# A change to a kernel

A Trainium2 kernel in raw Bass. Each change is traced through the code before it is run; then its result is given, and at the end why.

## The inputs

The reference program's inputs, by name, type and shape:

~~~text
x: float32 [2, 512, 128]
cond_1024: float32 [2, 128]
L0_cond_weight: float32 [128, 128]
L0_attn_w_qkv: float32 [384, 128]
L0_attn_w_out: float32 [128, 128]
L0_cond2_W_router: float32 [8, 256]
L0_cond2_router_bias: float32 [8]
L0_cond2_s_w1: float32 [2, 256, 128]
L0_cond2_s_w3: float32 [2, 256, 128]
L0_cond2_s_w2: float32 [2, 128, 256]
L0_cond2_r_w1: float32 [8, 128, 128]
L0_cond2_r_w2: float32 [8, 128, 128]
L0_ffn_W1: float32 [128, 32]
L0_ffn_b1: float32 [32]
L0_ffn_W2: float32 [32, 8]
L0_ffn_b2: float32 [8]
L0_ffn_Wa: float32 [8, 128, 512]
L0_ffn_Wb: float32 [8, 512, 128]
~~~

## The kernel

This version passes the check below. Parts that the changes do not touch are left out, as marked.

~~~python
import numpy as np
from contextlib import ExitStack
import concourse.bass as bass
from concourse import mybir
ALU = mybir.AluOpType
ACT = mybir.ActivationFunctionType
AX = mybir.AxisListType
F32 = mybir.dt.float32
F32R = mybir.dt.float32r
BF16 = mybir.dt.bfloat16
U32 = mybir.dt.uint32
P = 128
B, S, D = 2, 512, 128
NT = B * S
H, HD = 16, 8
HG = 4
NG = H // HG
GROUPS = B * NG
KB = S // P
VC = 2 * HD
PARTS = 3
TOP = HG * PARTS * HD
ROWS = TOP + 2 * HG
BUFS = 3
STU = 6
BIG = -1.0e30
BANK = 512
EXPERTS, SHARED, HID_S, HID_R = 8, 2, 256, 128
# ... lines 29 to 33 left out
MX_LIST = [(n, u) for n in range(GROUPS) for u in range(len(MX_UNITS[n]))]
# ... lines 35 to 45 left out
BY_PE = 1
# ... lines 47 to 49 left out
for _n in range(GROUPS):
    ST_ORDER += [("exp", _n, _u) for _u in range(STU)]
# ... lines 52 to 58 left out
for _n in range(GROUPS):
    RING_ORDER += [("max", *_u) for _i in range(LAY_AT) for _u in max_units(_n, _i)]
    RING_ORDER += [("lay", _n + 1)] if _n + 1 < GROUPS else []
# ... lines 62 to 64 left out
AT = {
# ... lines 66 to 76 left out
    "exp 1": [11],
# ... lines 78 to 96 left out
LAG = 3
ZSLOTS = 4
UP_COLS = SHARED * 2 * HID_S + EXPERTS * HID_R
DN_COLS = (SH_UNITS + EXPERTS) * D
C_ID, C_MASK, C_HEAD, C_END = 0, 128, 256, 256 + HG
S2 = S // 2
# ... lines 103 to 109 stand in the diff
def due(name, i):
    return [k for k, at_ in enumerate(AT[name]) if at_ == i]
def program(nc, io, scratch, out):
    ctx = ExitStack()
    with ctx:
        def sb(name, shape, dt=F32):
# ... lines 116 to 118 left out
        psum = ctx.enter_context(nc.psum_tensor("psum", [P, 8, BANK], F32))
        ST, PV, QM = psum[:, 2:6, :], psum[:, 6, :], psum[:, 7, :]
        OUT, MISC = psum[:, 7, :], psum[:, 6, :]
# ... lines 122 to 128 left out
        small = sb("small", [P, W_END])
# ... lines 130 to 135 left out
        stacked = sb("stacked", [P, 2 * GROUPS, S], F32R)
        v_all = sb("v_all", [P, (GROUPS * KB * HG + 1) * VC])
        q_pad = [sb(f"q_pad{s}", [P, HG, S], F32R) for s in range(2)]
        k_two = [sb(f"k_pad{s}", [P, HG, S], F32R) for s in range(2)]
        row_max = [sb(f"row_max{s}", [P, KB, HG]) for s in range(2)]
        max_pad = [sb(f"max_pad{s}", [P, KB, P], BF16) for s in range(2)]
        probs = [sb(f"probs{s}", [P, 3, HG, BANK]) for s in range(2)]
# ... lines 143 to 145 left out
        sums = sb("sums", [P, B, S // HD])
        x1 = sb("x1", [P, NT])
        raw = sb("raw", [P, UP_COLS + DN_COLS])
        up_hi = sb("up_hi", [P, UP_COLS], F32R)
        up_lo = sb("up_lo", [P, UP_COLS], F32R)
        dn_hi = sb("dn_hi", [P, DN_COLS], F32R)
# ... lines 152 to 157 stand in the diff
        consts, pattern, w_cond_sq = p0[:, 0:C_END], p0[:, 11 * BANK:12 * BANK], p1[:, 10, 0:D]
        w_mod = p1[:, 0, 0:B * D].rearrange("p (b o) -> p b o", b=B)
        turns = raw[:, 0:2 * S].rearrange("p (h t c) -> p h t c", h=2, t=2)
        w_qk = raw[:, 2 * S:2 * S + 4 * D].rearrange("p (i t d) -> p i t d", i=2, t=2)
        w_v = raw[:, 2 * S + 4 * D:2 * S + 5 * D]
        w_cond = raw[:, 2 * S + 5 * D:2 * S + 6 * D]
        at = 2 * S + 6 * D
# ... lines 165 to 170 left out
        flat = [t[:].rearrange("p c j k -> p (c j) k") for t in probs]
# ... lines 172 to 174 left out
        x1_hi, x1_lo = stacked[:, 0:2, :], stacked[:, 2:4, :]
        x2_hi, x2_lo = stacked[:, 4:6, :], stacked[:, 6:8, :]
        zone_w = [stacked[:, 8:12, :], stacked[:, 12:16, :], k_two[0][:], k_two[1][:]]
# ... lines 178 to 216 left out
            _, b, w = UNITS[i]
            return zw_all[:, b, w // ZM:w // ZM + 1]
        def sum_of(i):
            return MISC if UNITS[i][:2] == ("zone", 1) else OUT
        zw_all = sb("zw_all", [P, B, TOPZ])
# ... lines 222 to 228 stand in the diff
            ld_sele sele_zero sele_ready gates_zero logits expneg gate_step gate_ready gateT_full gateT_copied
            up_full act_done silu_done h_ready hi_done lo_done down_done x2_ready x2_hi_ready x2_lo_ready
            x12_ready z_hid z_tanh z_logit z_step z_diff z_exp z_w z_bc z_all a_hi b_hi a_lo b_lo y_ready stored_y
            euler_ready""".split()
# ... lines 233 to 239 stand in the diff
         ld_sele, sele_zero, sele_ready, gates_zero, logits, expneg, gate_step, gate_ready, gateT_full, gateT_copied,
         up_full, act_done, silu_done, h_ready, hi_done, lo_done, down_done, x2_ready, x2_hi_ready, x2_lo_ready,
         x12_ready, z_hid, z_tanh, z_logit, z_step, z_diff, z_exp, z_w, z_bc, z_all, a_hi, b_hi, a_lo, b_lo, y_ready,
         stored_y, euler_ready) = (sems[n] for n in names)
        q_padded = [sem(f"q_padded{s}") for s in range(2)]
        k_padded = [[sem(f"k_padded{s}{x}") for x in "ab"] for s in range(BUFS)]
        ones_rows = [sem(f"ones_rows{s}") for s in range(BUFS)]
        spilled_1 = [sem(f"spilled_1{x}") for x in "qk"]
        spilled = [sem(f"spilled_{x}") for x in "qk"]
        ld_stack = {n: [sem(f"ld_stack{x}{n}") for x in "qk"] for n in range(BY_PE, GROUPS)}
# ... lines 250 to 260 left out
        def dn_col(kind, i):
            return i * D if kind == "shared" else (SH_UNITS + i) * D
# ... lines 263 to 279 left out
        laid_all = scratch[GROUPS + 1:].rearrange("n p t -> (n p) t")
        def laid_row(n, i):
            return (i * (GROUPS - BY_PE) + n - BY_PE) * TOP
        ones_dram = laid_all[laid_row(GROUPS, 1):laid_row(GROUPS, 1) + 2 * HG * HG, :]
        def laid(n, i):
            return laid_all[laid_row(n, i):laid_row(n, i) + TOP, :]
        def laid_parts(first, last, i):
            at = laid_row(first, i)
            return laid_all[at:at + (last - first) * TOP, :].rearrange("(x r) t -> x r t", r=PARTS)
        def spill(queue, first, last, i, done):
# ... lines 290 to 293 left out
            queue.wait_ge(hi_ready, 4 * b + (i + 1 if b else 3 + i))
            queue.dma_start(parts[:, hi, :], f32_of(qk_hi[q, i, :]).unsqueeze(1).broadcast_to(
                [32 * (last - first), 2, S])).then_inc(done[i], 16)
            queue.wait_ge(lo_ready, 4 * b + (i + 1 if b else 3 + i))
            queue.dma_start(parts[:, lo, :], f32_of(qk_lo[q, i, :])).then_inc(done[i], 16)
        def head_rows(j):
            return slice(j * PARTS * HD, (j + 1) * PARTS * HD)
        def slot_of(*item):
            return 2 * (ST_ORDER.index(item) % 2)
# ... lines 303 to 305 left out
        def _(sp):
            sp.dma_start(cond[:], io["condT"]).then_inc(ld_cond, 16)
            sp.dma_start(xT[:, 0:S2], io["xT"][:, 0:S2]).then_inc(ld_xa, 16)
            sp.dma_start(xT[:, S2:S], io["xT"][:, S2:S]).then_inc(ld_xb, 16)
            sp.dma_start(turns[:, 0, :, :], io["rotary"][:, 0:S].rearrange("p (t c) -> p t c", t=2)).then_inc(ld_rota, 16)
            sp.dma_start(pattern, io["pattern"]).then_inc(ld_sel, 16)
            sp.dma_start(turns[:, 1, :, :], io["rotary"][:, S:2 * S].rearrange("p (t c) -> p t c", t=2)).then_inc(ld_rotb, 16)
            sp.dma_start(xT[:, cols(1)], io["xT"][:, cols(1)]).then_inc(ld_x1, 16)
            sp.dma_start(consts, io["consts"]).then_inc(ld_const, 16)
            sp.wait_ge(causal_zero, 1)
            sp.dma_start(causal[:, S - P:S], io["consts"][:, C_MASK:C_HEAD]).then_inc(ld_const, 16)
            def pad_q(n):
# ... lines 318 to 320 left out
                for j in range(HG):
                    q = head_rows(j)
                    sp.dma_start(f32_of(q_pad[s][q, j, :]), laid(n, 0)[q, :]).then_inc(q_padded[s], 16)
            def pad_k(n, pairs=(0, 1)):
                s = n % BUFS
                if n >= BUFS:
                    sp.wait_ge(st_full, (n - 2) * STU)
                for h2 in pairs:
                    if n < BY_PE:
# ... lines 330 to 337 stand in the diff
            def load_k(n):
                sp.dma_start(f32_of(stacked[0:TOP, n, :]), laid(n, 1)).then_inc(ld_stack[n][1], 16)
            def load_q(n):
                if n >= BUFS:
                    sp.wait_ge(st_full, (n - 2) * STU)
                sp.dma_start(f32_of(q_mov[n % BUFS][0:TOP, :]), laid(n, 0)).then_inc(ld_stack[n][0], 16)
# ... lines 344 to 346 left out
            def load_experts(k):
                c = slice(k * S, (k + 1) * S)
                if k == 0:
                    sp.wait_ge(v_ready, B)
                    sp.wait_ge(roped_ready, 6)
                sp.dma_start(raw[:, c], io["experts"][:, c]).then_inc(ld_raw[k], 16)
            def gather(b):
# ... lines 354 to 358 left out
                sp.dma_start(sums[0:rows, b, :], heads[:, HD, :].rearrange("h (c t) -> h c t", c=HD)
# ... lines 360 to 363 left out
                sp.dma_start(packed_out[0:rows, :], heads[:, 0:HD, :]).then_inc(packed, 16)
            def spread_inverse(b):
                rows = EARLY if b else P
                heads = rows // HD
                inverse = scratch[GROUPS][b * H:b * H + heads, :]
                sp.wait_ge(inv_ready, b + 1)
                sp.dma_start(inverse.rearrange("h (c t) -> (h c) t", c=HD), sums[0:rows, b, :]).then_inc(inv_stored, 16)
                sp.wait_ge(inv_stored, 16 * (b + 1))
                sp.dma_start(packed_sum[0:rows, :], inverse.unsqueeze(1).broadcast_to([heads, HD, S])
                             ).then_inc(packed, 16)
            sp.dma_start(ones_dram, io["ones"]).then_inc(ones_out, 16)
            sp.wait_ge(ones_out, 16)
            for s in range(BUFS):
# ... lines 377 to 379 left out
            sp.wait_ge(pads_zero, 1)
            pad_k(0, (0,))
            sp.wait_ge(spilled_1[0], 16 * SPILLS)
            sp.wait_ge(q1_zero, 1)
# ... lines 384 to 388 left out
            load_q(1)
            sp.wait_ge(spilled[1], 16 * SPILLS)
            load_k(2)
            sp.wait_ge(spilled[0], 16 * SPILLS)
            pad_q(2)
            sp.wait_ge(pads_zero, 2)
            pad_k(1)
            sp.wait_ge(k2_zero, 1)
            load_q(2)
            pad_k(2)
            sp.dma_start(small[:], io["small"]).then_inc(ld_small, 16)
            sp.dma_start(gate_rows[:], io["sel_e"]).then_inc(ld_sele, 16)
            for n in range(GROUPS):
                if n == 1:
                    for written in spilled:
                        sp.wait_ge(written, 2 * 16 * SPILLS)
                if n + 3 < GROUPS:
                    load_k(n + 3)
                    pad_q(n + 3)
                if n == 0:
                    spill(sp, NG, GROUPS, 0, spilled)
                if n + 3 < GROUPS:
                    pad_k(n + 3)
                    load_q(n + 3)
                if n == 0:
                    spill(sp, NG, GROUPS, 1, spilled)
                if n == NG:
                    spread_inverse(0)
                if n < GROUPS - 1:
# ... lines 418 to 424 left out
            sp.wait_ge(pv_full, GROUPS)
            for lo in range(0, ZONES, 4):
                sp.dma_start(zone_a[:, lo:lo + 4, :],
                             io["L0_ffn_Wa"][lo:lo + 4].rearrange("e p f -> p e f")).then_inc(ld_zones, 16)
                sp.dma_start(zone_b[:, lo:lo + 4, :].rearrange("p e (m d) -> p e m d", m=ZM),
                             io["L0_ffn_Wb"][lo:lo + 4].rearrange("e (m p) d -> p e m d", p=P)).then_inc(ld_zones, 16)
# ... lines 431 to 435 left out
        def _(pool):
            G = nc.gpsimd
            G.memset(max_pad[0][:], 0.0).then_inc(pads_early, 1)
            G.memset(f32_of(sel[:, 0, :, :]), 0.0).then_inc(sel_zero, 1)
            G.memset(dexp[:], -0.5).then_inc(exp_set, 1)
            G.memset(causal[:, 0:S - P], 0.0).then_inc(causal_zero, 1)
            pool.wait_ge(ld_cond, 32)
            G.tensor_tensor(w_cond_sq, w_cond, w_cond, ALU.mult).then_inc(sq_ready, 1)
            pool.wait_ge(exp_set, 1)
            pool.wait_ge(dvar_ready, 1)
            G.tensor_tensor(dinv[:], dvar[:], dexp[:], ALU.pow).then_inc(dinv_ready, 1)
            G.memset(f32_of(k_pad[0][0:TOP]), 0.0).then_inc(pads_zero, 1)
            pool.wait_ge(lo_ready, 4)
            G.memset(v_all[:], 1.0).then_inc(v_ones, 1)
            G.memset(f32_of(k_pad[1][0:TOP]), 0.0).then_inc(pads_zero, 1)
# ... lines 451 to 456 stand in the diff
                if k == UP_COLS // S:
                    for written in spilled:
                        pool.wait_ge(written, 2 * 16 * SPILLS)
                G.tensor_tensor(lo[:, c:c + S], raw[:, at_:at_ + S], f32_of(hi[:, c:c + S]),
                                ALU.subtract).then_inc(w_lo, 1)
            def turn(i):
                pool.wait_ge(pj_copied, i + 1)
                if i == 0:
                    pool.wait_ge(m_ready, 1)
                for t, o in enumerate((rope_c[i], rope_s[i])):
                    G.tensor_tensor(o.rearrange("p (h c) -> p h c", h=2),
                                    unrot[:, 2 * i + t, :].rearrange("p (h c) -> p h c", h=2),
                                    turns[:, :, t, :], ALU.mult).then_inc(rope_ready, 1)
# ... lines 470 to 475 stand in the diff
                for c in range(3):
                    pool.wait_ge(exp_done, STU * n + 2 * c + 2)
                    if c == 1 and n + 1 < GROUPS:
                        pool.wait_ge(m_ready, n + 2)
                    for o in ((0,) if c < 2 else (0, 2 * P)):
                        tri = probs[n % 2][:, c, :, o:o + P]
# ... lines 482 to 491 stand in the diff
                        for written in spilled:
                            pool.wait_ge(written, 16 * SPILLS)
                        G.tensor_tensor(qk_lo[:, c - 1, :], roped[:, c - 1, :], f32_of(qk_hi[:, c - 1, :]),
                                        ALU.subtract).then_inc(lo_ready, 1)
                    if c and (n, 2 * c - 2) in SPLITS:
                        split_low(SPLITS[n, 2 * c - 2])
                if n == NG:
                    pool.wait_ge(rep_ready, 2 * BY_PE + 2)
                    G.memset(f32_of(sel_e), 0.0).then_inc(sele_zero, 1)
                if n == GROUPS - 2:
                    for b in range(B):
                        pool.wait_ge(mx_full, len(MX_LIST))
                        G.memset(f32_of(gates_t[b]), 0.0).then_inc(gates_zero, 1)
            for i in LO_POOL:
                if i == EXP_UNITS:
                    pool.wait_ge(x1_hi_ready, B)
                    G.tensor_tensor(x1_lo[:, 1, :], x1[:, cols(1)], f32_of(x1_hi[:, 1, :]),
# ... lines 509 to 514 left out
                G.tensor_tensor(h_lo[i % RING], hidden[i % RING], f32_of(h_hi[i % RING]),
                                ALU.subtract).then_inc(lo_done, 1)
            for b in range(B):
                pool.wait_ge(x1_ready, b + 1)
                pool.wait_ge(x2_ready, b + 1)
                G.tensor_tensor(x12[:, b, :], x1[:, cols(b)], x2[:, b, :], ALU.add).then_inc(x12_ready, 1)
# ... lines 521 to 523 left out
                G.tensor_tensor(zexp[:, b, :], euler[0:1, 0, 0:TOPZ], zdiff[:, b, :], ALU.pow).then_inc(z_exp, 1)
                for k in range(TOPZ):
                    z = b * TOPZ + k
                    w = zone_w[z % ZSLOTS]
                    zone = G.value_load(zidx[0:1, b, k:k + 1], min_val=0, max_val=ZONES - 1)
                    pool.wait_ge(a_hi, z + 1)
                    G.tensor_tensor(w[:, 1, :], zone_a[:, bass.ds(zone, 1), :], f32_of(w[:, 0, :]),
                                    ALU.subtract).then_inc(a_lo, 1)
                    G.tensor_copy(w[:, 2, :], zone_b[:, bass.ds(zone, 1), :]).then_inc(b_hi, 1)
                    pool.wait_ge(b_hi, z + 1)
                    G.tensor_tensor(w[:, 3, :], zone_b[:, bass.ds(zone, 1), :], f32_of(w[:, 2, :]),
                                    ALU.subtract).then_inc(b_lo, 1)
        @block.vector
        def _(dve):
            V = nc.vector
            V.memset(f32_of(q_pad[1][0:TOP]), 0.0).then_inc(q1_zero, 1)
            dve.wait_ge(ld_cond, 32)
            V.tensor_scalar(ys[:], cond[:], float(np.float32(1.0) / np.sqrt(np.float32(D))), None,
                            ALU.mult).then_inc(ys_ready, 1)
            dve.wait_ge(ys_ready, 1)
            V.tensor_tensor(ys_sq[:], ys[:], ys[:], ALU.mult).then_inc(ys_ready, 1)
            for b in range(B):
                V.tensor_scalar(w_mod[:, b, :], w_cond, ys[:, b:b + 1], None, ALU.mult).then_inc(mod_ready, 1)
            dve.wait_ge(dsum_ready, 1)
            V.tensor_scalar(dvar[:], QM[:, 0:B], 1e-8, None, ALU.add).then_inc(dvar_ready, 1)
            dve.wait_ge(dinv_ready, 1)
            dve.wait_ge(cond_ready, 1)
            V.tensor_scalar(xc[:, 0, 0:S2], first_cond(0), dinv[:, 0:1], None, ALU.mult).then_inc(xc_ready[0], 1)
            def half(h):
                return slice(h * S2, (h + 1) * S2)
            def rotate(i, h):
                dve.wait_ge(qk_ready, 2 * h + i + 1)
                V.tensor_tensor(rope_t[i][h], first_turn(i, h), turns[:, h, :, :],
                                ALU.mult).then_inc(rope_ready, 1)
            def add_turned(i, h):
                dve.wait_ge(rope_ready, 2 * h + i + 1)
                V.tensor_tensor(roped[:, i, half(h)], rope_t[i][h][:, 0, :], rope_t[i][h][:, 1, :],
                                ALU.add).then_inc(roped_ready, 1)
            def take_low(i, h):
                dve.wait_ge(hi_ready, 2 * h + i + 1)
                V.tensor_tensor(qk_lo[:, i, half(h)], roped[:, i, half(h)], f32_of(qk_hi[:, i, half(h)]),
                                ALU.subtract).then_inc(lo_ready, 1)
            def reduce_max(n, u):
                s = n % 2
                dve.wait_ge(mx_full, units_to(n, u + 1))
                for j, qb, o in MX_UNITS[n][u]:
                    width = P * (qb + 1)
                    scores = ring("max", n, u)[:, o:o + width]
                    last = V.tensor_tensor_reduce(scores, scores,
# ... lines 573 to 575 left out
            def place_max(n):
# ... lines 577 to 582 left out
                V.tensor_scalar(max_rows[s][:, :, :, 0], row_max[s][:], -1.0, None, ALU.mult).then_inc(mhi_ready, 1)
                dve.wait_ge(mhi_ready, n + 1)
                V.scalar_tensor_tensor(max_rows[s][:, :, :, 1], row_max[s][:], -1.0, max_rows[s][:, :, :, 0],
                                       ALU.mult, ALU.subtract).then_inc(m_ready, 1)
# ... lines 587 to 590 left out
            def normalise(b):
                rows = EARLY if b else P
                dve.wait_ge(packed, 32 * (b + 1))
                V.tensor_tensor(packed_out[0:rows, :], packed_out[0:rows, :], packed_sum[0:rows, :],
                                ALU.mult).then_inc(onorm_ready, 1)
            def invert_last():
# ... lines 597 to 599 left out
                V.tensor_copy(inv_last[:], inv_few[:].rearrange("p (t j) -> p t j", t=KB).unsqueeze(3).broadcast_to(
                    [P, KB, HG, 32])).then_inc(last_inv, 1)
            def normalise_last():
                dve.wait_ge(spread_full, 1)
                V.tensor_tensor(o_sb[1][:], o_sb[1][:], MISC, ALU.mult).then_inc(last_norm, 1)
            def residual(b):
                dve.wait_ge(proj_ready, b + 1)
                bank = ring("out", 0) if b == 0 else MISC
                V.tensor_tensor(x1[:, cols(b)], bank, xT[:, cols(b)], ALU.add).then_inc(x1_ready, 1)
# ... lines 609 to 668 left out
            def weigh_zones(b):
# ... lines 670 to 672 left out
                V.tensor_scalar(zw[:, b, :], zexp[:, b, :], zinv[:, b:b + 1], None, ALU.mult).then_inc(z_w, 1)
# ... lines 674 to 677 left out
            def finish_hidden(i):
# ... lines 679 to 687 left out
                if kind == "shared":
                    if i:
                        dve.wait_ge(h_ready, i)
                    V.scalar_tensor_tensor(silu, act_out[r], 1.0, pair[:, 0, :], ALU.add,
                                           ALU.mult).then_inc(silu_done, 1)
                    n_silu[0] += 1
                    dve.wait_ge(silu_done, n_silu[0])
                    V.tensor_tensor(hidden_of(i), silu, pair[:, 1, :], ALU.mult).then_inc(h_ready, 1)
                else:
                    V.tensor_tensor(hidden_of(i), act_out[r], pair[:, 1, :], ALU.mult).then_inc(h_ready, 1)
# ... lines 698 to 738 left out
            dve.wait_ge(ld_small, 16)
            dve.wait_ge(mx_reduced, len(MX_LIST))
            for b in range(B):
                V.tensor_copy(temb[:, b, :], cond[:, b:b + 1].broadcast_to([P, P])).then_inc(temb_ready, 1)
# ... lines 743 to 775 left out
        def _(act):
            A = nc.scalar
            act.dma_start(w_cond, io["L0_cond_weight"]).then_inc(ld_cond, 16)
            act.dma_start(w_qk[:, 0, :, :], io["w_all"][:, 0:2 * D].rearrange("p (t d) -> p t d", t=2)).then_inc(ld_wq, 16)
            act.dma_start(w_qk[:, 1, :, :], io["w_all"][:, 2 * D:4 * D].rearrange("p (t d) -> p t d", t=2)).then_inc(ld_wk, 16)
            act.dma_start(w_v, io["w_all"][:, 4 * D:5 * D]).then_inc(ld_wv, 16)
            act.wait_ge(q1_zero, 1)
            A.copy(k_pad[2][0:TOP], f32_of(q_pad[1][0:TOP])).then_inc(k2_zero, 1)
            def take_sel():
                q = slice(0, 32)
                act.wait_ge(sel_zero, 1)
                act.wait_ge(ld_sel, 16)
                A.copy(sel[q, 0, :, :], pattern[q, :].rearrange("p (t m) -> p t m", t=4)).then_inc(sel_ready, 1)
            def half(h):
                return slice(h * S2, (h + 1) * S2)
            def take_hi_half(i, h):
                act.wait_ge(roped_ready, 2 * h + i + 1)
                A.copy(qk_hi[:, i, half(h)], roped[:, i, half(h)]).then_inc(hi_ready, 1)
            def take_hi(i):
                act.wait_ge(roped_ready, 4 + i + 1)
                act.wait_ge(rep_ready, 2 * BY_PE + 2)
                for written in spilled:
                    act.wait_ge(written, 16 * SPILLS)
                A.copy(qk_hi[:, i, :], roped[:, i, :]).then_inc(hi_ready, 1)
            def place_q0(j, h):
# ... lines 801 to 803 left out
                A.activation(q_pad[0][0:TOP, j, half(h)], first_stack(0, h)[0:TOP, :], ACT.Identity,
                             scale=consts[0:TOP, C_HEAD + j:C_HEAD + j + 1]).then_inc(q0_placed, 1)
            def copy_k0(h):
                act.wait_ge(rep_ready, 2 * h + 2)
                A.copy(stacked[0:TOP, 0, half(h)], first_stack(1, h)[0:TOP, :]).then_inc(rep_copied, 1)
            def copy_q0(h):
                act.wait_ge(rep_ready, 2 * h + 1)
                A.copy(q_mov[0][0:TOP, half(h)], first_stack(0, h)[0:TOP, :]).then_inc(rep_copied, 1)
            def modulated(b, o, bank):
                act.wait_ge(cond_ready, 2 + b)
                act.wait_ge(dinv_ready, 1)
                A.activation(o, bank, ACT.Identity, scale=dinv[:, b:b + 1]).then_inc(xc_ready[1 + b], 1)
            def copy_v(b):
                act.wait_ge(v_ready, b + 1)
                if b == 0:
                    act.wait_ge(v_ones, 1)
                v_cols = v_all[:, 0:GROUPS * KB * HG * VC].rearrange("p (n k j c) -> p n k j c", n=GROUPS, k=KB, j=HG)
                for kb in range(KB):
                    A.copy(v_cols[:, b * NG:(b + 1) * NG, kb, :, 0:HD],
                           ring("v", b)[:, kb * P:(kb + 1) * P].rearrange("p (g j d) -> p g j d", g=NG, j=HG)
                           ).then_inc(v_copied, 1)
            def copy_projection(i):
                act.wait_ge(qk_ready, 4 + i + 1)
                at_ = slot_of("project", i)
                A.copy(unrot[:, 2 * i:2 * i + 2, :], ST[:, at_:at_ + 2, :]).then_inc(pj_copied, 1)
            def exp(n, u):
                s = n % 2
                c, h2 = divmod(u, 2)
                act.wait_ge(st_full, STU * n + u + 1)
                if n >= 2 and u == 0:
# ... lines 834 to 843 stand in the diff
            def copy_pv(n):
                act.wait_ge(pv_full, n + 1)
                if n >= 2:
                    act.wait_ge(stored[n % 2], 16 * (n // 2))
                A.copy(o_sb[n % 2][:], PV).then_inc(pv_copied, 1)
            def x1_high(b):
                act.wait_ge(x1_ready, b + 1)
                A.copy(x1_hi[:, b, :], x1[:, cols(b)]).then_inc(x1_hi_ready, 1)
            def activate(i):
# ... lines 853 to 862 left out
                if kind == "shared":
                    func, scale = ACT.Tanh, 0.5
                elif kind == "routed":
                    func, scale = ACT.Gelu, 1.0
                else:
                    func, scale = ACT.Gelu_apprx_tanh, 1.0
                o = hidden_of(i) if kind == "zone" else act_out[r]
                A.activation(o, pair_of(i)[:, 0, :], func, scale=scale).then_inc(act_done, 1)
            def hidden_hi(i):
# ... lines 872 to 879 left out
                if UNITS[i][0] == "zone":
                    if UNITS[i][2] == 0:
                        act.wait_ge(z_all, UNITS[i][1] + 1)
                    A.activation(h_hi[r], hidden_of(i), ACT.Identity, scale=weight_of(i)).then_inc(hi_done, 1)
                else:
                    A.copy(h_hi[r], hidden_of(i)).then_inc(hi_done, 1)
            def gates_t_copy(b):
                act.wait_ge(gateT_full, b + 1)
                act.wait_ge(gates_zero, B)
                A.copy(gates_t[b][0:2 * EXPERTS, :], psum[0:2 * EXPERTS, 7 - b, :]).then_inc(gateT_copied, 1)
            def finish_experts(b):
                act.wait_ge(down_done, EXP_UNITS * (b + 1))
                A.activation(x2[:, b, :], OUT, ACT.Identity, scale=1.0 / 16.0,
                             accum_out=pooled[:, b:b + 1]).then_inc(x2_ready, 1)
                act.wait_ge(x2_ready, b + 1)
                A.copy(x2_hi[:, b, :], x2[:, b, :]).then_inc(x2_hi_ready, 1)
            def zone_a_high(z):
                b, k = divmod(z, TOPZ)
                act.wait_ge(z_diff, b + 1)
                zone = A.value_load(zidx[0:1, b, k:k + 1], min_val=0, max_val=ZONES - 1)
# ... lines 900 to 903 left out
                A.copy(zone_w[z % ZSLOTS][:, 0, :], zone_a[:, bass.ds(zone, 1), :]).then_inc(a_hi, 1)
            def router_tanh(b):
                act.wait_ge(z_hid, b + 1)
                A.activation(hid[:, b:b + 1], MISC[0:RH, 64:65], ACT.Tanh, scale=1.0 / S,
                             bias=small[0:RH, W_B1:W_B1 + 1]).then_inc(z_tanh, 1)
            def exp_of_minus_logits(b):
                act.wait_ge(logits, b + 1)
                bank = (ring("route", 0) if b == 0 else MISC)[:, 0:KB * EXPERTS]
                A.activation(e_neg[b], bank.rearrange("p (t e) -> p t e", t=KB), ACT.Exp,
                             scale=-1.0).then_inc(expneg, 1)
            def split_high(k):
                hi, lo, c, at_ = chunks[k]
# ... lines 916 to 919 left out
                A.copy(hi[:, c:c + S], raw[:, at_:at_ + S]).then_inc(w_hi, 1)
# ... lines 921 to 936 left out
            A.copy(ident_r[:], consts[:, C_ID:C_MASK]).then_inc(const_ready, 1)
# ... lines 938 to 999 left out
        def _(pe):
# ... lines 1001 to 1015 left out
            def modulate():
                pe.wait_ge(mod_ready, 2)
                pe.wait_ge(ld_x1, 16)
                pe.wait_ge(rope_ready, 1)
                T.matmul(psum[:, 2, :], w_mod[:, 1, :], xT[:, cols(1)], start=True, stop=True).then_inc(cond_ready, 1)
            def wait_slot(*item):
                k = ST_ORDER.index(item)
                if k < 2:
                    pe.wait_ge(q0_placed, 2 * HG)
                    pe.wait_ge(rep_copied, 4)
                    return
                kind, n, *u = ST_ORDER[k - 2]
                if kind == "exp":
                    pe.wait_ge(exp_done, STU * n + u[0] + 1)
                else:
                    pe.wait_ge(pj_copied, n + 1)
            def wait_ring(*item):
                k = RING_ORDER.index(item)
                if k < len(RING_BANKS):
                    if k == 1:
                        pe.wait_ge(xc_ready[1], 1)
                    elif k == 2:
                        pe.wait_ge(rep_copied, 1)
# ... lines 1039 to 1042 left out
                elif kind == "v":
                    pe.wait_ge(v_copied, KB * (n + 1))
                else:
                    pe.wait_ge(qm_copied, n + 1)
            def project_half(i, h):
# ... lines 1048 to 1052 left out
                last.then_inc(qk_ready, 1)
            def project(i):
                pe.wait_ge(xc_ready[2], 1)
                if i == 0:
                    pe.wait_ge(rope_ready, 2)
                    at_ = 0
                else:
                    wait_slot("project", i)
                    at_ = slot_of("project", i)
                for t in range(2):
                    last = T.matmul(ST[:, at_ + t, :], w_qk[:, i, t, :], xc[:, 1, :], start=True, stop=True)
                last.then_inc(qk_ready, 1)
            def project_v(b):
# ... lines 1066 to 1073 left out
                last.then_inc(v_ready, 1)
            def stack_half(i, h):
                pe.wait_ge(sel_ready, 1)
                pe.wait_ge(lo_ready, 2 * h + i + 1)
# ... lines 1078 to 1080 left out
                else:
                    pe.wait_ge(rope_ready, i + 1)
                bank = first_stack(i, h)
                half = slice(h * S2, (h + 1) * S2)
                T.matmul(bank, sel[:, 0, 2 * i, :], qk_hi[:, i, half], start=True, stop=False)
                T.matmul(bank, sel[:, 0, 2 * i + 1, :], qk_lo[:, i, half], start=False, stop=True).then_inc(rep_ready, 1)
            def scores_for_max(n, u):
                s = n % 2
                pieces = MX_UNITS[n][u]
                if n == 0:
                    if u < 2 * HG:
                        pe.wait_ge(q0_placed, u + 1)
                    if u in (0, HG):
                        pe.wait_ge(rep_copied, 1 + u // HG)
                elif u == 0:
                    pe.wait_ge(q_padded[s], 16 * HG * ((n + 1) // 2))
                    pe.wait_ge(ld_stack[n][1], 16)
                wait_ring("max", n, u)
                bank = ring("max", n, u)
                if len(pieces) == HG:
                    pe.wait_ge(ld_stack[n][0], 16)
                    for padded in k_padded[n % BUFS]:
                        pe.wait_ge(padded, 32 * (n // BUFS + 1))
                    last = T.matmul(bank.rearrange("p (j k) -> p j k", j=HG), q_mov[n % BUFS][0:TOP, 0:P],
                                    k_pad[n % BUFS][0:TOP, :, 0:P], start=True, stop=True)
                else:
                    for j, qb, o in pieces:
                        width = max(2 * P, P * (qb + 1))
                        last = T.matmul(bank[:, o:o + width], q_pad[s][0:TOP, j, qb * P:(qb + 1) * P],
                                        stacked[0:TOP, n, 0:width], start=True, stop=True)
# ... lines 1111 to 1120 left out
            def scores_for_exp(n, u):
                s = n % BUFS
                c, h2 = divmod(u, 2)
                if u == 0:
                    pe.wait_ge(qm_copied, n + 1)
                    if n == 0:
                        pe.wait_ge(rep_copied, 4)
                    else:
                        pe.wait_ge(ld_stack[n][0], 16)
                    if n < BUFS:
                        pe.wait_ge(ones_rows[s], 16)
# ... lines 1132 to 1148 stand in the diff
                pe.wait_ge(masked, 3 * n + c + 1)
                if kb == 0 and lo == 0:
                    pe.wait_ge(v_copied, KB * (n // NG + 1))
                    if n:
                        pe.wait_ge(pv_copied, n)
                    else:
                        pe.wait_ge(xc_ready[2], 1)
                o = lo - kb * P + (2 * P if kb == 3 else 0)
                for j in range(HG):
                    v0 = ((n * KB + kb) * HG + j) * VC
                    last = T.matmul(PV[32 * j:32 * j + 32, lo:hi], v_all[:, v0:v0 + 32],
                                    probs[n % 2][:, c, j, o:o + hi - lo], start=(kb == 0 and lo == 0),
                                    stop=(kb == KB - 1), skip_group_check=True)
                if kb == KB - 1:
                    last.then_inc(pv_full, 1)
# ... lines 1164 to 1186 left out
            def project_out(b):
                pe.wait_ge(onorm_ready, b + 1)
                pe.wait_ge(ld_small, 16)
                if b == 0:
                    wait_ring("out", 0)
                    T.matmul(ring("out", 0), small[:, W_OUT:W_OUT + D], packed_out[:],
                             start=True, stop=True).then_inc(proj_ready, 1)
                else:
                    pe.wait_ge(last_norm, 1)
                    T.matmul(MISC, small[0:EARLY, W_OUT:W_OUT + D], packed_out[0:EARLY, :], start=True, stop=False)
                    T.matmul(MISC, small[:, W_LAST:W_LAST + D], o_sb[1][:], start=False,
                             stop=True).then_inc(proj_ready, 1)
            def turn_sums():
                pe.wait_ge(pv_copied, GROUPS)
                for t in range(KB):
                    last = T.matmul(MISC[:, t * HG:(t + 1) * HG], o_sb[1][:, t * P:(t + 1) * P],
                                    small[:, W_SPREAD:W_SPREAD + HG], start=True, stop=True)
# ... lines 1204 to 1210 left out
            def route_experts(b):
# ... lines 1212 to 1215 left out
                bank = ring("route", 0) if b == 0 else MISC
                T.matmul(bank[:, 0:KB * EXPERTS], temb[:, b, :], small[:, W_RT:W_RB], start=True, stop=True)
# ... lines 1218 to 1226 left out
            def up(i):
# ... lines 1228 to 1232 left out
                elif i < RING:
                    pe.wait_ge(exp_done, GROUPS * STU)
# ... lines 1235 to 1268 left out
            def down(i):
# ... lines 1270 to 1274 left out
                if first:
                    if i == 0:
                        pe.wait_ge(gateT_copied, 1)
                    elif kind == "shared":
                        pe.wait_ge(x2_ready, b)
                    elif b == 0:
# ... lines 1281 to 1289 left out
                else:
                    c = dn_col(kind, w)
                    hi, lo = dn_hi[:, c:c + D], dn_lo[:, c:c + D]
                three(sum_of(i), hi, lo, h_hi[r], h_lo[r], first, final).then_inc(down_done, 1)
            def transpose_gates(b):
                pe.wait_ge(gate_ready, b + 1)
                if b == 0:
                    pe.wait_ge(qm_copied, GROUPS)
# ... lines 1298 to 1302 left out
            def zone_hidden(b):
# ... lines 1304 to 1308 left out
                T.matmul(MISC[0:RH, 64:65], small[:, W_Z1:W_Z1 + RH], pooled[:, b:b + 1],
                         start=True, stop=True).then_inc(z_hid, 1)
            def zone_logits(b):
                pe.wait_ge(z_tanh, b + 1)
                T.matmul(MISC[0:1, 72:80], hid[:, b:b + 1], small[0:RH, W_Z2:W_Z2 + ZONES],
# ... lines 1314 to 1317 left out
            for n in range(GROUPS):
                def maximum(i):
                    for unit in max_units(n, i):
                        scores_for_max(*unit)
                scores_for_exp(n, 0)
                maximum(0)
                scores_for_exp(n, 1)
                maximum(1)
                maximum(2)
# ... lines 1327 to 1340 stand in the diff
                weigh_v(n, 0, 0, S)
                maximum(7)
                if n + 1 < GROUPS:
                    lay_max_under_q(n + 1)
                if n == 0:
                    project_v(1)
                maximum(8)
                scores_for_exp(n, 5)
                if n == GROUPS - 1:
                    route_experts(0)
                maximum(9)
                maximum(10)
            up(0)
            weigh_v(GROUPS - 1, 1, P, S)
            weigh_v(GROUPS - 1, 2, 2 * P, S)
            weigh_v(GROUPS - 1, 3, 3 * P, S)
# ... lines 1357 to 1377 left out
def host_constants():
    pattern = np.zeros((4, 32, P), np.float32)
    for j in range(HG):
        for d in range(HD):
            src = j * HD + d
            for t, parts in enumerate(((0, 1), (2,), (0, 2), (1,))):
                for r in parts:
                    pattern[t, src, (j * HD + d) * PARTS + r] = 1.0
    consts = np.zeros((P, C_END), np.float32)
    consts[:, C_ID:C_MASK] = np.eye(P, dtype=np.float32)
    k, q = np.mgrid[0:P, 0:P]
    consts[:, C_MASK:C_HEAD] = np.where(k > q, np.float32(BIG), np.float32(0.0)).T
    consts[0:TOP, C_HEAD:C_END] = np.arange(TOP)[:, None] // (PARTS * HD) == np.arange(HG)[None, :]
    sel_e = np.zeros((2 * EXPERTS, EXPERTS * P), np.float32)
    for e in range(EXPERTS):
        sel_e[[e, EXPERTS + e], e * P:(e + 1) * P] = 1.0
    half = HD // 2
    inv = (1.0 / np.power(np.float32(10000.0), np.arange(half, dtype=np.float32) / np.float32(half))).astype(np.float32)
    ang = (np.arange(S, dtype=np.float32)[:, None] * inv[None, :]).astype(np.float64)
    cos = np.cos(ang).astype(np.float32).T
    sin = np.sin(ang).astype(np.float32).T
    cos = np.tile(np.concatenate([cos, cos]), (H, 1))
    sin = np.tile(np.concatenate([-sin, sin]), (H, 1))
    half_ = [np.concatenate([cos[:, c], sin[:, c]], axis=1) for c in (slice(0, S2), slice(S2, S))]
    return consts, np.tile(pattern.transpose(1, 0, 2).reshape(32, 4 * P), (4, 1)), sel_e, np.concatenate(half_, axis=1)
def swapped(w):
    return w.reshape(-1, 2, HD // 2, D)[:, ::-1].reshape(-1, D)
def laid_out(inputs):
    a = {k: np.asarray(v) for k, v in inputs.items()}
    consts, pattern, sel_e, rotary = host_constants()
    wq = a["L0_attn_w_qkv"]
    rot = swapped(wq[:2 * D])
    ones = np.repeat(np.repeat(np.eye(HG, dtype=np.float32), 2, axis=0).reshape(-1, 1), S, axis=1)
    small = np.zeros((P, W_END), np.float32)
    small[:, W_OUT:W_OUT + D] = a["L0_attn_w_out"].T
# ... lines 1413 to 1418 stand in the diff
    small[:, W_RB:W_RB + EXPERTS] = a["L0_cond2_router_bias"][None, :]
    small[:, W_IOTA:W_IOTA + EXPERTS] = np.arange(EXPERTS)[None, :]
    small[:, W_Z1:W_Z1 + RH] = a["L0_ffn_W1"]
    small[0:RH, W_Z2:W_Z2 + ZONES] = a["L0_ffn_W2"]
    small[0:RH, W_B1] = a["L0_ffn_b1"]
    small[0, W_B2:W_B2 + ZONES] = a["L0_ffn_b2"]
    up = np.stack([a["L0_cond2_s_w1"], a["L0_cond2_s_w3"]], axis=1)
    experts = [up.transpose(3, 0, 1, 2).reshape(D, -1), a["L0_cond2_r_w1"].transpose(2, 0, 1).reshape(D, -1),
               a["L0_cond2_s_w2"].reshape(SHARED, D, HID_S // P, P).transpose(3, 0, 2, 1).reshape(P, -1),
               a["L0_cond2_r_w2"].transpose(2, 0, 1).reshape(HID_R, -1)]
    arrays = {
        "xT": a["x"].reshape(NT, D).T, "condT": a["cond_1024"].T, "L0_cond_weight": a["L0_cond_weight"],
        "w_all": np.concatenate([wq[0:D], rot[0:D], wq[D:2 * D], rot[D:2 * D], wq[2 * D:]]).T,
        "rotary": rotary, "consts": consts, "ones": ones, "pattern": pattern, "sel_e": sel_e,
        "small": small,
        "experts": np.concatenate(experts, axis=1),
        "L0_ffn_Wa": a["L0_ffn_Wa"], "L0_ffn_Wb": a["L0_ffn_Wb"],
    }
    return {k: np.ascontiguousarray(v) for k, v in arrays.items()}
def kernel(**inputs):
# ... lines 1439 to 1442 left out
    io = {n: nc.dram_tensor("in_" + n, a.shape, F32, kind="ExternalInput").ap() for n, a in arrays.items()}
    scratch = nc.dram_tensor("scratch", (GROUPS + 1 + -(-(2 * (GROUPS - BY_PE) * TOP + 2 * HG * HG) // P), P, S), F32, kind="Internal").ap()
    out = nc.dram_tensor("out_0_dram", (D, NT), F32, kind="ExternalOutput").ap()
    program(nc, io, scratch, out)
    r = run_bass_kernel_spmd(nc, [{"in_" + n: a for n, a in arrays.items()}], core_ids=[0])
    return np.ascontiguousarray(r.results[0]["out_0_dram"].T).reshape(B, S, D)
~~~

## The check

Each version is built for the chip and then run in the instruction-level simulator with its race detector on. The run must end, and the outputs must be finite and agree with the reference within bounds. A version can fail by a data race, a semaphore race, a deadlock, NaN or inf, wrong values, a read of memory that it has not written, or a refusal by the build. The simulator fills memory that was never written with NaN and refuses most reads of bytes that still belong to an earlier tile.

## Change 1, to the kernel above

~~~diff
--- before.py
+++ after.py
@@ -103,7 +103,8 @@
 W_OUT, W_R, W_RT, W_RB, W_IOTA, W_Z1, W_Z2, W_B1, W_B2 = 0, 128, 136, 168, 176, 184, 216, 224, 225
 W_SPREAD = W_B2 + ZONES
 W_LAST = W_SPREAD + HG
-W_END = W_LAST + D
+W_HEAD = W_LAST + D
+W_END = W_HEAD + HG
 EARLY = (NG - 1) * HG * HD
 def f32_of(ap):
     return ap.bitcast(F32)
@@ -152,6 +153,7 @@
         dn_lo = sb("dn_lo", [P, DN_COLS], F32R)
         k_pad = [k_two[0][:], k_two[1][:], stacked[:, 8:12, :]]
         q_mov = [q_two[:, 0, :], q_two[:, 1, :], stacked[:, 12, :]]
+        q_last = stacked[:, 13, :].rearrange("p (j t) -> p j t", j=HG)
         max_rows = [m[:, :, TOP:ROWS].rearrange("p k (j t) -> p k j t", t=2) for m in max_pad]
         p0 = probs[0][:].rearrange("p c j k -> p (c j k)")
         p1 = probs[1][:].rearrange("p c j k -> p (c j) k")
@@ -222,7 +224,7 @@
         names = """
             ld_cond ld_xa ld_xb ld_x1 ld_wq ld_wk ld_wv ld_rota ld_rotb ld_sel ld_const ld_small ld_zones
             pads_early ys_ready sq_ready dsum_ready dinv_ready mod_ready exp_set dvar_ready cond_ready
-            qk_ready v_ready v_copied rope_ready roped_ready hi_ready lo_ready sel_zero sel_ready causal_zero q1_zero k2_zero pads_zero ones_out q0_placed pj_copied v_ones
+            qk_ready v_ready v_copied rope_ready roped_ready hi_ready lo_ready sel_zero sel_ready causal_zero q1_zero k2_zero pads_zero ones_out k_ones q_last_ready q0_placed pj_copied v_ones
             const_ready rep_ready rep_copied mx_full mx_reduced mhi_ready m_ready qm_full qm_copied st_full
             exp_done masked pv_full pv_copied packed
             temb_ready w_hi w_lo ld_sums inv_ready inv_stored onorm_ready sums_turned few_ready spread_full last_inv last_norm proj_ready x1_ready x1_hi_ready x1_lo_ready
@@ -233,7 +235,7 @@
         sems = {n: sem(n) for n in names}
         (ld_cond, ld_xa, ld_xb, ld_x1, ld_wq, ld_wk, ld_wv, ld_rota, ld_rotb, ld_sel, ld_const, ld_small, ld_zones,
          pads_early, ys_ready, sq_ready, dsum_ready, dinv_ready, mod_ready, exp_set, dvar_ready, cond_ready,
-         qk_ready, v_ready, v_copied, rope_ready, roped_ready, hi_ready, lo_ready, sel_zero, sel_ready, causal_zero, q1_zero, k2_zero, pads_zero, ones_out, q0_placed, pj_copied,
+         qk_ready, v_ready, v_copied, rope_ready, roped_ready, hi_ready, lo_ready, sel_zero, sel_ready, causal_zero, q1_zero, k2_zero, pads_zero, ones_out, k_ones, q_last_ready, q0_placed, pj_copied,
          v_ones, const_ready, rep_ready, rep_copied, mx_full, mx_reduced, mhi_ready, m_ready, qm_full, qm_copied,
          st_full, exp_done, masked, pv_full, pv_copied, packed,
          temb_ready, w_hi, w_lo, ld_sums, inv_ready, inv_stored, onorm_ready, sums_turned, few_ready, spread_full, last_inv, last_norm, proj_ready, x1_ready, x1_hi_ready, x1_lo_ready,
@@ -330,8 +332,8 @@
                         sp.wait_ge(rep_copied, 2)
                     for j in (2 * h2, 2 * h2 + 1):
                         q = head_rows(j)
-                        src = f32_of(stacked[q, n, :]) if n < BY_PE else laid(n, 1)[q, :]
-                        sp.dma_start(f32_of(k_pad[s][q, j, :]), src).then_inc(k_padded[s][h2], 16)
+                        src = f32_of(stacked[q, n, 0:3 * P]) if n < BY_PE else laid(n, 1)[q, 0:3 * P]
+                        sp.dma_start(f32_of(k_pad[s][q, j, 0:3 * P]), src).then_inc(k_padded[s][h2], 16)
             def set_ones(s):
                 sp.dma_start(f32_of(k_pad[s][TOP:ROWS, :, :]), ones_dram.rearrange("(r j) t -> r j t", j=HG)
                              ).then_inc(ones_rows[s], 16)
@@ -451,6 +453,7 @@
             G.memset(max_pad[1][:], 0.0).then_inc(pads_early, 1)
             G.memset(ones_row[:], 1.0)
             G.memset(euler[:], float(np.e)).then_inc(euler_ready, 1)
+            G.memset(f32_of(stacked[TOP:ROWS, 0:GROUPS, 3 * P:S]), 1.0).then_inc(k_ones, 1)
             def split_low(k):
                 hi, lo, c, at_ = chunks[k]
                 pool.wait_ge(w_hi, k + 1)
@@ -470,6 +473,17 @@
             def turned(i):
                 pool.wait_ge(rope_ready, 4 + 2 * i + 2)
                 G.tensor_tensor(roped[:, i, :], rope_c[i], rope_s[i], ALU.add).then_inc(roped_ready, 1)
+            def spread_last_queries(n):
+                pool.wait_ge(qm_copied, n + 1)
+                if n == 0:
+                    pool.wait_ge(ld_small, 16)
+                    pool.wait_ge(rep_copied, 4)
+                else:
+                    pool.wait_ge(st_full, STU * n)
+                    pool.wait_ge(ld_stack[n][0], 16)
+                G.tensor_tensor(q_last[0:ROWS], f32_of(q_mov[n % BUFS][0:ROWS, 3 * P:S]).unsqueeze(1).broadcast_to([ROWS, HG, P]),
+                                small[0:ROWS, W_HEAD:W_END].unsqueeze(2).broadcast_to([ROWS, HG, P]),
+                                ALU.mult).then_inc(q_last_ready, 1)
             turn(0)
             turned(0)
             for n in range(GROUPS):
@@ -482,10 +496,13 @@
                         last = G.affine_select(out=tri, in_=tri, compare_op=ALU.is_ge, fill=0.0, base=0,
                                                pattern=[[0, HG], [1, P]], channel_multiplier=-1)
                     last.then_inc(masked, 1)
+                    if c == 2 and n + 1 < GROUPS:
+                        spread_last_queries(n + 1)
                     if n == 0 and c == 0:
                         turn(1)
                     if n == 0 and c == 1:
                         turned(1)
+                        spread_last_queries(0)
                     if n == 0 and c:
                         pool.wait_ge(hi_ready, 4 + c)
                         pool.wait_ge(rep_ready, 2 * BY_PE + 2)
@@ -834,10 +851,17 @@
                     act.wait_ge(pv_full, n - 1)
                 if n == 1 and u == 4:
                     act.wait_ge(roped_ready, 6)
-                w = (BANK, 3 * P, 3 * P)[c]
-                A.activation(probs[s][:, c, 2 * h2:2 * h2 + 2, 0:w],
-                             ST[:, slot_of("exp", n, u):slot_of("exp", n, u) + 2, 0:w], ACT.Exp,
-                             scale=float(1.0 / np.sqrt(np.float32(HD)))).then_inc(exp_done, 1)
+                at_ = slot_of("exp", n, u)
+                if c < 2:
+                    w = S - c * P
+                    o, scores = probs[s][:, c, 2 * h2:2 * h2 + 2, 0:w], ST[:, at_:at_ + 2, 0:w]
+                elif h2 == 0:
+                    o = probs[s][:, 2, :, 0:2 * P]
+                    scores = ST[:, at_:at_ + 2, :].rearrange("p b (j q) -> p (b j) q", j=2)
+                else:
+                    o = probs[s][:, 2, :, 2 * P:3 * P]
+                    scores = ST[:, at_, :].rearrange("p (j q) -> p j q", j=HG)
+                A.activation(o, scores, ACT.Exp, scale=float(1.0 / np.sqrt(np.float32(HD)))).then_inc(exp_done, 1)
             def copy_qm(n):
                 act.wait_ge(qm_full, n + 1)
                 A.copy(q_mov[n % BUFS][TOP:ROWS, :], ring("lay", n)[TOP:ROWS, :]).then_inc(qm_copied, 1)
@@ -1132,17 +1156,22 @@
                 if c == 0:
                     pe.wait_ge(k_padded[s][h2], 32 * (n // BUFS + 1))
                 wait_slot("exp", n, u)
-                for i in range(2):
-                    j = 2 * h2 + i
-                    bank = ST[:, slot_of("exp", n, u) + i, :]
-                    q, k = q_mov[s][0:ROWS, :], k_pad[s][0:ROWS, j, :]
-                    if c < 2:
-                        last = T.matmul(bank[:, 0:S - c * P], k[:, c * P:(c + 1) * P], q[:, c * P:S],
+                at_ = slot_of("exp", n, u)
+                q = q_mov[s][0:ROWS, :]
+                if c < 2:
+                    for i in range(2):
+                        k = k_pad[s][0:ROWS, 2 * h2 + i, c * P:(c + 1) * P]
+                        last = T.matmul(ST[:, at_ + i, 0:S - c * P], k, q[:, c * P:S], start=True, stop=True)
+                elif h2 == 0:
+                    for j in range(HG):
+                        o = j % 2 * 2 * P
+                        last = T.matmul(ST[:, at_ + j // 2, o:o + 2 * P], k_pad[s][0:ROWS, j, 2 * P:3 * P], q[:, 2 * P:S],
                                         start=True, stop=True)
-                    else:
-                        T.matmul(bank[:, P:3 * P], k[:, 3 * P:S], q[:, 2 * P:S], start=True, stop=True)
-                        last = T.matmul(bank[:, 0:2 * P], k[:, 2 * P:3 * P], q[:, 2 * P:S],
-                                        start=True, stop=True)
+                else:
+                    pe.wait_ge(k_ones, 1)
+                    pe.wait_ge(q_last_ready, n + 1)
+                    last = T.matmul(ST[:, at_, :].rearrange("p (j q) -> p j q", j=HG), stacked[0:ROWS, n, 3 * P:S],
+                                    q_last[0:ROWS], start=True, stop=True)
                 last.then_inc(st_full, 1)
             def weigh_v(n, kb, lo, hi):
                 c = min(kb, 2)
@@ -1327,14 +1356,13 @@
                 if n:
                     weigh_v(n - 1, 1, P, S)
                     weigh_v(n - 1, 2, 2 * P, S)
+                    weigh_v(n - 1, 3, 3 * P, S)
                 maximum(3)
-                if n:
-                    weigh_v(n - 1, 3, 3 * P, S)
                 scores_for_exp(n, 2)
-                maximum(4)
                 scores_for_exp(n, 3)
                 if n == GROUPS - 1:
                     project_out(0)
+                maximum(4)
                 maximum(5)
                 maximum(6)
                 scores_for_exp(n, 4)
@@ -1413,6 +1441,8 @@
     for j in range(HG):
         small[32 * j + HD, W_SPREAD + j] = 1.0
         small[32 * j:32 * j + HD, W_LAST:W_LAST + D] = small[EARLY + j * HD:EARLY + (j + 1) * HD, W_OUT:W_OUT + D]
+    small[0:TOP, W_HEAD:W_END] = np.arange(TOP)[:, None] // (PARTS * HD) == np.arange(HG)[None, :]
+    small[TOP:ROWS, W_HEAD:W_END] = np.arange(2 * HG)[:, None] // 2 == np.arange(HG)[None, :]
     wr = a["L0_cond2_W_router"]
     small[:, W_R:W_R + EXPERTS] = wr[:, 0:D].T
     small[:, W_RT:W_RB] = np.tile(wr[:, D:2 * D].T, (1, KB))
~~~

### Trace

1. Hunks in order.
- `small` grows by HG=4 columns, `W_HEAD:W_END`.
- `q_last` is `stacked[:, 13, :]` viewed as [P, 4, 128].
- New semaphores `k_ones` and `q_last_ready`, in both lists at the same position.
- `pad_k` copies columns 0:384 only.
- Pool memset of `stacked[96:104, 0:8, 384:512]` to 1.0, raising `k_ones`.
- New `spread_last_queries(n)` on Pool: reads `q_mov[n%3]` and `small`, writes `q_last`.
- It is called for n+1 at c==2, and for 0 at n==0, c==1.
- `exp`: u=4 covers key block 2 for all heads from two banks; u=5 covers block 3 from one bank.
- `scores_for_exp`: matching matmuls; u=5 reads `stacked[0:104, n, 384:512]` and `q_last`.
- PE order: `weigh_v(n-1,3)` moves before `maximum(3)`; `maximum(4)` moves after `scores_for_exp(n,3)`.
- Host fills the head mask in `small`.

2. Counts on `q_last_ready`. Pool order: n=0,c=1 gives spread(0), value 1; n=0,c=2 gives spread(1), value 2; n=6,c=2 gives spread(7), value 8. `pe.wait_ge(q_last_ready, n + 1)` in u=5 of group n matches that order.

3. Does spread(n+1) overwrite `q_last` while the PE still reads it? It waits `st_full >= STU*(n+1)`; for spread(1) that is 6, raised by the u=5 matmul of group 0 itself. For spread(7) it is 42, group 6's u=5. Write after read is closed by that line.

4. Deadlock on the new waits? spread(0) stands after `exp_done >= 4` and needs `qm_copied >= 1`, `rep_copied >= 4`, both already required by `scores_for_exp(0,0)`. It also needs `ld_small`, which SP issues after `pad_k(2)`. Before it SP waits `spilled[1]`, `spilled[0]` at `16*SPILLS`, `pads_zero >= 2`, `k2_zero`. The old Pool code at n=0,c=1 already waits `spilled` at the same count, and `pads_zero` comes from Pool's prologue. The first spill's issue point is left out. spread(n+1) at c==2 needs `qm_copied >= n+2`; `lay_max_under_q(n+1)` is issued before `scores_for_exp(n,5)`, and `masked` has been raised before the spread blocks. `ld_stack[n+1][0]` was already needed by `scores_for_exp(n+1,0)`. For n > 0 the PE's wait in u=5 of group n needs Pool to have passed group n-1, c=2, which needs exp(n-1,5), lay(n) and `ld_stack[n][0]`. No cycle appears in the printed lines.

5. Reads of `q_mov` by Pool. Rows 0:96 come from `copy_q0` (`rep_copied >= 4`) or `load_q` (`ld_stack[n][0]`), rows 96:104 from `copy_qm` (`qm_copied >= n+1`). All three are waited on. The later overwrite `load_q(n+3)` waits `st_full >= (n+1)*6`, the u=5 matmul of group n, which itself waited `q_last_ready >= n+1`, raised at completion of the spread. `copy_qm(n+3)` waits `qm_full`, raised by a PE instruction issued after that u=5 matmul; the Trainium skill page "PSUM — Partial Sum Buffer" states matmuls complete in program order. Both overwrites follow the read.

6. Aliases in `stacked`. Slot 13 is distinct from `k_pad[2]` (8:12) and `q_mov[2]` (12). It belongs to `zone_w[1]` (12:16), written after `z_diff` or `a_hi`, which follow the experts, all downstream of the PE's last u=5. The memset covers rows 96:104 of slots 0:8; `load_k` and `copy_k0` write rows 0:96 only, so they are disjoint. Slots 0:2 later become `x1_hi`. `x1_high(0)` waits `x1_ready`, raised by `residual(0)` after `project_out(0)`, which the PE issues in group 7 after `scores_for_exp(0,5)` waited `k_ones`. So the memset precedes that write, and the u=5 reads of slots 0 and 1 finished in groups 0 and 1. Slots 6 and 7 become `x2_lo`, written after the down projections, which the PE runs after group 7. `x1_lo` batch 0 goes to slot 2, read last in group 2. The new stationary read of `stacked[0:96, n]` is covered by `ld_stack[n][1]`, waited at `scores_for_max(n,0)`, or `rep_copied >= 4` for n=0.

7. `k_pad` columns 384:512. No remaining printed matmul reads them: c<2 reads up to 256, u=4 reads 256:384, the max unit reads 0:128. Increments per DMA are unchanged, so `32*(n//BUFS+1)` still holds.

8. Arithmetic of u=5. Output [key, j, q] = sum over rows r of `stacked[r,n,384+key]` times `q_mov[r,384+q]*mask[r,j]`. Rows 0:96 are masked by `r//24 == j`, the same head split as `head_rows`. Rows 96:104 carry ones against max rows masked by `(r-96)//2 == j`, matching `ones = repeat(eye(HG), 2)`. Output is 4×128 = 512 fp32, one bank, contiguous. The exp writes `probs[:,2,:,256:384]`; `weigh_v(kb=3, lo=384)` gives o = 256, width 128. The mask at o=256 is the diagonal block. It agrees with the old layout, where bank columns 256:384 held block 3 against queries 384:512.

9. Arithmetic of u=4. Heads 0,1 go to bank `at_` columns 0:256 and 256:512, heads 2,3 to `at_+1`. Each has start and stop; a second start clears bits but not data, and nothing accumulates. The view `(b j) q` gives head 2b+j, written to `probs[:,2,:,0:256]`; `weigh_v(kb=2, lo=256)` reads o=0, width 256. Heads 2,3 of `k_pad` were waited at u=1. Every column read by exp was written in that unit.

10. Masking and `probs`. Pool's c=2 waits `exp_done >= 6n+6`, covering u=4 and u=5. exp(n,0) waits `pv_full >= n-1`; `weigh_v(n-1,3)` moving earlier only raises it sooner, and it needs the same `masked` value 3(n-1)+3 as `weigh_v(n-1,2)` just before. The order among ring items is unchanged: maximum(3), (4), (5) still run in index order, and ST items keep theirs. `project_out(0)` in group 7 now precedes maximum(4); group 7 has no next group's units unless the left-out `max_units` gives it some, and those lines are left out. A shifted ring wait there needs `reduce_max` of earlier units only, while `normalise(0)` on DVE precedes the position in either order if DVE order followed the old PE order; the DVE schedule is left out.

11. Legality. The memset starts at partition 96, a quadrant start, in SBUF, through `f32_of` like the other memsets. The Pool multiply has both inputs at partition 0, 104 partitions, zero-step free dims, and an F32R output, the form `split_low` uses for `lo`. The u=5 matmul has both operands F32R, K=104, 128 stationary columns. Ones are exact, so rounding is no concern. `small` grows 16 bytes per partition. Pool neighbours: `turned(1)` writes `roped`, affine_select writes `probs`, neither shared with `q_last`.

12. Weighing. No certain fault was found. The riskiest new access is Pool's rewrite of `q_last` against the PE's read, closed by `pool.wait_ge(st_full, STU * n)` and `pe.wait_ge(q_last_ready, n + 1)`. Residual risk lies in unprinted schedules: a cycle through `ld_small` or the moved `maximum(4)`. The forecast is a pass.

Verdict before the run: it passes the check (chance of passing: 77 in 100).

### Result

The version failed with a data race.

~~~text
RaceCondition: Serialization hazard (Pool instruction with Q7 core 6 writing SBUF partitions 96-111 then Pool instruction with Q7 core 0 writing SBUF partitions 96-111): the earlier instruction is Pool instruction #17 and engine Pool is only synchronized with Pool instructions through #11 when the current instruction issues; two Q7 cores both reading, or both writing, the same 16 SBUF partitions at the same time can corrupt data and hang the Pool engine (seen on trn2 hardware). Make the Pool engine wait for the earlier instruction's completion before it issues the current one.
Earlier instruction:
I-259 :  PL Memset out=[dt.float32@t_euler_set:[[32, 128], [1, 32]]] mode=Const constant=1076754516  update:S[euler_ready]++1
Current instruction:
I-260 :  PL Memset out=[dt.float32@t_stacked_set+786816:[[8192, 8], [512, 8], [1, 128]]] mode=Const constant=1065353216  update:S[k_ones]++1
~~~

## Trying a fix

The message pairs two Pool memsets. The earlier, #17, fills `euler` from partition 0, so its core 6 writes 96-111; it raises `euler_ready`. The current one, the change's `G.memset(f32_of(stacked[TOP:ROWS, ...` line, starts at partition TOP = 4*3*8 = 96. Cores count from the operand's start, so core 0 writes there. Pool is synchronized only through #11 and issue order is no barrier between cores. Step 11 checked the quadrant start, not core numbering. The same slip faces forward: `turn(0)` follows, and its waits `pj_copied` and `m_ready` do not cover `k_ones`; its operands likely span all partitions, putting core 6 against core 0. A repair that keeps this memset on Pool at this place needs a completion wait or an explicit drain on both sides. `spread_last_queries` starts at partition 0 and needs none.

~~~diff
--- before.py
+++ after.py
@@ -454,5 +454,7 @@
             G.memset(ones_row[:], 1.0)
             G.memset(euler[:], float(np.e)).then_inc(euler_ready, 1)
+            pool.wait_ge(euler_ready, 1)
             G.memset(f32_of(stacked[TOP:ROWS, 0:GROUPS, 3 * P:S]), 1.0).then_inc(k_ones, 1)
+            pool.wait_ge(k_ones, 1)
             def split_low(k):
                 hi, lo, c, at_ = chunks[k]
~~~

The first wait takes Pool's synchronization past #17 before core 0 touches 96-111; the second completes the shifted memset before `turn(0)`. Each semaphore has one printed increment, issued just before its wait, so neither wait can deadlock. No space is added. A fault hidden behind this stop remains possible: the left-out SP waits ahead of `ld_small`, or an alias of slot 13 in unprinted lines. Those look sound as far as printed, so a pass is likelier. Chance of passing: 80 in 100.

The patched version passed the check.

The run bears out the reported overlap and its cure: the wait on `euler_ready` separates the two memsets, and the check passes, though the patched version was not run on a chip. The wait on `k_ones` was not tested alone; that `turn(0)` needs it rests on the partitions of its outputs `rope_c` and `rope_s`, whose definitions are left out: the memset only writes, so under the reported rule only a write can pair with it. The patch keeps the whole change and gives up the overlap of this fill with its Pool neighbours.

## Why change 1 failed

The deciding rule comes from the message: two Q7 cores must not both write, or both read, the same 16 partitions at once, even in different tensors. Before the change the `euler` memset was safe because the printed Pool instructions around it start at partition 0, which gives every core the same partitions throughout.

The message reports corruption and hangs on trn2. This pair was not run on a chip.

The trace in hindsight. Step 11 closed on likeness: "in SBUF, through `f32_of` like the other memsets." The other Pool memsets of the printed prologue start at partition 0, and this one does not. Its list of "Pool neighbours" was drawn up for `q_last`; the new memset's own neighbour, `G.memset(euler[:], ...)`, was never visited. Step 6 compares bytes within `stacked`, and a test for shared bytes cannot see an overlap between cores that write different tensors.

The printed prologue shows no Pool wait between the two memsets, and the Trainium skill page "GPSIMD Engine Reference" warns that consecutive Pool instructions are no barrier between cores. That should have raised the question. Step 12 called the rewrite of `q_last` the riskiest new access and placed the residual risk in unprinted schedules, while the reported pair stands in printed lines. The patched version leaves both the `q_last` order and the moved `maximum(4)` as they were, and it passed. The semaphore counts in steps 2, 3 and 5 recount correctly.

To carry over. When a change gives a GpSimd compute instruction an operand whose start partition differs from those of the Pool instructions before or after it, work out which core serves which partitions. Where two cores would both read, or both write, the same 16 partitions, look for a completion wait between the two instructions, even if the tensors are disjoint.
